# A change to a kernel

A Trainium2 kernel in raw Bass. Each change is traced through the code before it is run; then its result is given, and at the end why.

## The inputs

From the reference program:

~~~python
kernel_name = 'mk_macaron_d1_jaxref_r8_949e32'
~~~

The reference program's inputs, by name, type and shape:

~~~text
L0_attn_x: float32 [1, 2048, 128]
L0_attn_W_attn: float32 [128, 384]
L0_attn_b_attn: float32 [384]
L0_attn_W_proj: float32 [128, 128]
L0_attn_b_proj: float32 [128]
L0_ffn_wqkv: float32 [2, 128, 1536]
L0_ffn_q_scale: float32 [2, 64]
L0_ffn_k_scale: float32 [2, 64]
L0_ffn_wo: float32 [2, 512, 128]
L0_ffn_ln_g: float32 [2, 128]
L0_ffn_ln_b: float32 [2, 128]
L0_ffn_w1: float32 [2, 128, 682]
L0_ffn_b1: float32 [2, 682]
L0_ffn_w2: float32 [2, 341, 128]
L0_ffn_b2: float32 [2, 128]
~~~

## The kernel

This version passes the check below. Parts that the changes do not touch are left out, as marked.

~~~python
from contextlib import ExitStack
import numpy as np
import concourse.bass as bass
from concourse import mybir
F32 = mybir.dt.float32
F32R = mybir.dt.float32r
BF16 = mybir.dt.bfloat16
ALU = mybir.AluOpType
ACT = mybir.ActivationFunctionType
AX_X = mybir.AxisListType.X
P = 128
T = 2048
C = 128
NT = T // P
LN_EPS = 1e-5
MASKED = -1.0e30
DEPTH = 2
HEADS, DH, WINDOW = 8, 64, 64
INNER = HEADS * DH
HID = int(C * 4 * 2 / 3)
CH = [(0, 128), (128, 128), (256, HID - 256)]
NC_ = len(CH)
QK_SCALE = 8.0
# ... lines 24 to 26 left out
HG = H2 // NG
NQ = T // 512
MROW = 24
def past(eng, sem, value):
    if isinstance(value, int) and value <= 0:
        return
    eng.wait_ge(sem, value)
def steps(eng, first, last):
    with eng.Fori(first // 2, last // 2) as pair:
        for slot in range(2):
            yield 2 * pair + slot, slot
def groups(eng):
    yield 0
    with eng.Fori(1, NT // 4) as g:
        yield g
def tiles(eng, n=NT):
    for i in range(2):
# ... lines 44 to 50 stand in the diff
        nc.vector.bn_aggr(K.mv[:, i, :], K.st6[:, i, :]).then_inc(S["ln_aggr"], 1)
    dve.wait_ge(S["ln_aggr"], 16 * (n + 1))
    nc.vector.tensor_scalar(K.vare[:, :], K.mv[:, :, 1], LN_EPS, None, ALU.add).then_inc(S["ln_var"], 1)
# ... lines 54 to 60 stand in the diff
    act.wait_ge(S["ln_var"], n + 1)
    nc.scalar.activation(K.sd[:, :], K.vare[:, :], ACT.Sqrt).then_inc(S["ln_sd"], 1)
class Keep:
    def __init__(self, nc, stack):
        def sb(name, shape, dt=F32):
            return stack.enter_context(nc.sbuf_tensor(name, shape, dt))
        self.x = sb("x_tok", [P, NT, C])
        self.y = sb("y_tok", [P, NT, C])
        self.ident = sb("ident", [P, P])
        self.identb = sb("identb", [P, P], BF16)
        self.st6 = sb("st6", [P, NT, 6])
        self.mv = sb("mv", [P, NT, 2])
        self.vare = sb("vare", [P, NT])
        self.sd = sb("sd", [P, NT])
        self.rstd = sb("rstd", [P, NT])
    def rstd_at(self, i):
        return self.rstd[:, :].rearrange("p (i o) -> p i o", o=1)[:, i, :]
def ffn_block(nc, K, S, dram, which):
    with ExitStack() as stack:
        def sb(name, shape, dt=F32):
            return stack.enter_context(nc.sbuf_tensor(f"{name}_{which}", shape, dt))
        qk = sb("qk", [P, NT, 2 * INNER])
        v = sb("v", [P, NT + 1, HEADS, DH + 1])
        rc = sb("rc", [P, NT, 2, DH // 2])
        rs = sb("rs", [P, NT, 2, 2, DH // 2])
        wqkv = sb("wqkv", [P, 3 * INNER])
        wo = sb("wo", [P, INNER // P, C])
        w1 = sb("w1", [P, 2 * HID])
        w2 = sb("w2", [P, NC_, C])
        b1 = sb("b1", [P, 2 * NC_])
# ... lines 91 to 107 stand in the diff
        oT = sb("oT", [P, INNER // P, P])
# ... lines 109 to 123 stand in the diff
            return ap[:, 6:8, 0:4 * (DH + 1)].rearrange("p b (h d) -> p b h d", d=DH + 1)
        block = stack.enter_context(nc.Block())
        @block.sync
        def _(sp):
            def load_qkv(l, L):
                past(sp, S["qkv"], 16 * L)
                past(sp, S["qk_out"], 16 * L)
                sp.dma_start(wqkv[:, :], dram["wqkv"][l]).then_inc(S["w_qkv"], 16)
                sp.dma_start(qks[:, 0, :], dram["q_scale"][l:l + 1, :].partition_broadcast(P)
                             .rearrange("p o d -> p (o d)")).then_inc(S["w_qkv"], 16)
                sp.dma_start(qks[:, 1, :], dram["k_scale"][l:l + 1, :].partition_broadcast(P)
                             .rearrange("p o d -> p (o d)")).then_inc(S["w_qkv"], 16)
            def load_wo(l, L):
                past(sp, S["wo_mm"], 16 * L)
                sp.dma_start(wo[:, :, :], dram["wo"][l].rearrange("(b p) n -> p b n", p=P)).then_inc(S["w_o"], 16)
            def load_mlp(l, L):
                past(sp, S["w2_mm"], 4 * L)
                past(sp, S["gelu"], 12 * L)
                past(sp, S["gate"], 12 * L)
                col = lambda ap: ap.rearrange("(p o) -> p o", o=1)
                sp.dma_start(w1[:, :], dram["w1"][l]).then_inc(S["w_mlp"], 16)
                sp.dma_start(lng[:, :], col(dram["ln_g"][l])).then_inc(S["w_mlp"], 16)
                sp.dma_start(lnb[:, :], col(dram["ln_b"][l])).then_inc(S["w_mlp"], 16)
                for c, (h0, hc) in enumerate(CH):
                    sp.dma_start(w2[0:hc, c, :], dram["w2"][l, h0:h0 + hc, :]).then_inc(S["w_mlp"], 16)
                    for half in range(2):
                        sp.dma_start(b1[0:hc, half * NC_ + c:half * NC_ + c + 1],
                                     col(dram["b1"][l, half * HID + h0:half * HID + h0 + hc])
# ... lines 152 to 161 stand in the diff
            sp.dma_start(maskf[:, :, :], dram["local_mask"]).then_inc(S["consts"], 16)
            sp.dma_start(rc[:, :, :, :], dram["rope_c"]).then_inc(S["rope_in"], 16)
            sp.dma_start(rs[:, :, :, :, :], dram["rope_s"]).then_inc(S["rope_in"], 16)
            load_qkv(0, DEPTH * which)
            load_wo(0, DEPTH * which)
            load_mlp(0, DEPTH * which)
            for l in range(DEPTH):
                L = DEPTH * which + l
                sp.wait_ge(S["v_out"], 16 * (L + 1))
                if l + 1 < DEPTH:
                    load_qkv(l + 1, L + 1)
                if l == 0:
                    sp.wait_ge(S["v_ones"], 2 * (which + 1))
# ... lines 175 to 185 stand in the diff
            if which == 1:
                sp.wait_ge(S["x_ffn"], which + 1)
                sp.dma_start(dram["out"].rearrange("(i p) c -> p i c", p=P), K.x[:, :, :]).then_inc(S["stored"], 16)
                sp.wait_ge(S["stored"], 16)
        @block.gpsimd
# ... lines 191 to 196 stand in the diff
                    pool.wait_ge(S["rope_in"], 32 * (which + 1))
                for g in groups(pool):
                    pool.wait_ge(S["inv_norm"], 4 * L + g + 1)
                    for j in range(4):
                        i, p = 4 * g + j, j % 2
                        nc.gpsimd.tensor_tensor(
                            qk[:, i].rearrange("p (h d) -> p h d", d=DH),
                            qk[:, i].rearrange("p (h d) -> p h d", d=DH),
                            ss[:, i].rearrange("p (h o) -> p h o", o=1).broadcast_to((P, 2 * HEADS, DH)),
                            ALU.mult).then_inc(S["unit"], 1)
                        pool.wait_ge(S["unit"], 16 * L + i + 1)
                        past(pool, S["rot"], 16 * L + i - 1)
                        nc.gpsimd.tensor_tensor(
# ... lines 210 to 224 stand in the diff
            for l in range(DEPTH):
                L = DEPTH * which + l
                nc.vector.memset(yT[C // 2:C, 0:1], 0.0).then_inc(S["first_zero"], 1)
                dve.wait_ge(S["w_qkv"], 48 * (L + 1))
                for g in groups(dve):
                    for j in range(4):
                        i, p = 4 * g + j, j % 2
                        dve.wait_ge(S["squares"], 16 * L + i + 1)
                        nc.vector.tensor_reduce(ss[:, i], sq[:, p].rearrange("p (h d) -> p h d", d=DH),
                                                AX_X, ALU.add).then_inc(S["sumsq"], 1)
                        dve.wait_ge(S["qkv"], 16 * L + i + 1)
                        nc.vector.tensor_tensor(
                            qk[:, i].rearrange("p (z h d) -> p z h d", z=2, d=DH),
                            ps[:, 2 * p:2 * p + 2].rearrange("p z (h d) -> p z h d", d=DH),
                            qks[:, :, :].rearrange("p z (o d) -> p z o d", o=1).broadcast_to((P, 2, HEADS, DH)),
                            ALU.mult).then_inc(S["qk_out"], 1)
                    four = slice(4 * g, 4 * g + 4) if isinstance(g, int) else bass.ds(4 * g, 4)
# ... lines 242 to 246 left out
                    nc.vector.reciprocal(nrm4[:, :, :], nrm4[:, :, :]).then_inc(S["norm_over"], 1)
                    dve.wait_ge(S["norm_over"], 4 * L + g + 1)
                    nc.vector.tensor_scalar(ss[:, four], nrm4[:, :, :], 1.0, None, ALU.mult).then_inc(S["inv_norm"], 1)
                def rotate(i, p):
                    dve.wait_ge(S["cos_part"], 16 * L + i + 1)
                    past(dve, S["rot"], 16 * L + i)
                    for z in range(2):
                        half = qk[:, i, z * INNER:(z + 1) * INNER].rearrange("p (h a d) -> p h a d", a=2, d=DH // 2)
                        nc.vector.tensor_tensor(
                            tb[:, z * INNER:(z + 1) * INNER].rearrange("p (h a d) -> p h a d", a=2, d=DH // 2)[:, :, ::-1, :],
                            half,
                            rs[:, i, z].rearrange("p (o a) d -> p o a d", o=1).broadcast_to((P, HEADS, 2, DH // 2)),
                            ALU.mult).then_inc(S["sin_part"], 1)
# ... lines 260 to 262 left out
                    nc.vector.tensor_tensor(qk2[:, p], ta[:, p], tb[:, :], ALU.add).then_inc(S["rot"], 1)
                def soften(i, p):
# ... lines 265 to 269 left out
                    nc.vector.tensor_tensor(
                        prob[:, p], scores,
                        mx[:, p].rearrange("p (h o) -> p h o", o=1).broadcast_to((P, HEADS, P)),
                        ALU.subtract).then_inc(S["less_max"], 1)
                def normalize(i, p):
                    dve.wait_ge(S["pv"], 16 * L + i + 1)
                    nc.vector.reciprocal(
                        rsum[:, p].rearrange("p (b h o) -> p b h o", b=2, o=1),
                        o_bank(ps)[:, :, :, DH:]).then_inc(S["row_sum"], 1)
                    dve.wait_ge(S["row_sum"], 16 * L + i + 1)
                    past(dve, S["otr"], 16 * L + i)
                    nc.vector.tensor_tensor(
                        ot[:, :].rearrange("p (b h d) -> p b h d", b=2, d=DH), o_bank(ps)[:, :, :, 0:DH],
                        rsum[:, p].rearrange("p (b h o) -> p b h o", b=2, o=1).broadcast_to((P, 2, 4, DH)),
                        ALU.mult).then_inc(S["o_norm"], 1)
# ... lines 285 to 290 stand in the diff
                    if not isinstance(i, int) or 2 <= i:
                        add_attn(i - 2)
                    if not isinstance(i, int) or i + 2 < NT:
# ... lines 294 to 299 stand in the diff
                    step(i, i)
                for i, p in steps(dve, 2, NT - 2):
# ... lines 302 to 333 stand in the diff
                    past(dve, S["w2_mm"], 4 * L + g - 1)
                    for c, (_, hc) in enumerate(CH):
                        u = NC_ * g + c
                        dve.wait_ge(S["gelu"], 12 * L + u + 1)
                        nc.vector.scalar_tensor_tensor(
                            out=hid[0:hc, g % 2, c, :], in0=ps[0:hc, 2 * (u % 2), :], scalar=b1[0:hc, c:c + 1],
                            in1=gel[0:hc, u % 2, :], op0=ALU.add, op1=ALU.mult).then_inc(S["gate"], 1)
# ... lines 341 to 343 left out
            dve.wait_ge(S["y_mlp"], 4 * DEPTH * (which + 1))
            nc.vector.scalar_tensor_tensor(
                out=K.x[:, :, :].rearrange("p i c -> p (i c)"), in0=K.y[:, :, :].rearrange("p i c -> p (i c)"),
                scalar=0.5, in1=K.x[:, :, :].rearrange("p i c -> p (i c)"),
                op0=ALU.mult, op1=ALU.add).then_inc(S["x_ffn"], 1)
        @block.scalar
        def _(act):
            ln_scalar(act, nc, K, S, 2 * which)
            for l in range(DEPTH):
                L = DEPTH * which + l
                def out_y(g):
                    n = 512 if g + 1 < NT // 4 else 511
                    act.wait_ge(S["tp"], 4 * L + g + 1)
                    nc.scalar.copy(yT[0:64, 512 * g:512 * g + 512], ps[0:64, 6 + g % 2, :]).then_inc(S["ht"], 1)
                    nc.scalar.copy(yT[64:P, 512 * g + 1:512 * g + 1 + n], ps[64:P, 6 + g % 2, 0:n]).then_inc(S["ht"], 1)
                def out_qkv(g):
                    for j in range(4):
# ... lines 361 to 363 left out
                        nc.scalar.activation(sq[:, p], ps[:, 2 * p:2 * p + 2].rearrange("p b n -> p (b n)"),
                                             ACT.Square).then_inc(S["squares"], 1)
                        nc.scalar.copy(v[:, i + 1, :, 0:DH],
                                       ps[:, 4 + p].rearrange("p (h d) -> p h d", d=DH)).then_inc(S["v_out"], 1)
                    four = slice(4 * g, 4 * g + 4) if isinstance(g, int) else bass.ds(4 * g, 4)
                    act.wait_ge(S["sumsq"], 16 * L + 4 * g + 4)
                    nc.scalar.activation(nrm[:, four], ss[:, four], ACT.Sqrt).then_inc(S["norms"], 1)
                act.wait_ge(S["v_ones"], 2 * (which + 1))
                out_y(0)
                out_y(1)
                for g in groups(act):
                    out_qkv(g)
                    if isinstance(g, int):
                        out_y(2)
                        out_y(3)
# ... lines 379 to 385 stand in the diff
                    past(act, S["pv"], 16 * L + i)
                    nc.scalar.copy(pt[:, :, :], ps[:, 4:6].rearrange("p b (h t) -> p (b h) t", t=P)).then_inc(S["pt"], 1)
                def out_ot(i):
                    act.wait_ge(S["otr"], 16 * L + i + 1)
                    past(act, S["wo_mm"], 16 * L + i)
                    nc.scalar.copy(oT[:, :, :], ps[:, 0].rearrange("p (b t) -> p b t", t=P)).then_inc(S["ot"], 1)
# ... lines 392 to 394 left out
                def step(i, p):
                    if not isinstance(i, int) or 2 <= i:
                        out_ot(i - 2)
                    if not isinstance(i, int) or 1 <= i <= NT:
                        out_pt(i - 1, 1 - p)
                    if not isinstance(i, int) or i + 1 < NT:
                        out_turned(i + 1, 1 - p, 1)
                    if not isinstance(i, int) or i < NT:
                        exps(i, p)
                    if not isinstance(i, int) or i + 1 < NT:
# ... lines 405 to 407 left out
                for i in range(2):
                    step(i, i)
                for i, p in steps(act, 2, NT - 2):
                    step(i, p)
# ... lines 412 to 424 stand in the diff
                    for c, (_, hc) in enumerate(CH):
                        u = NC_ * g + c
                        act.wait_ge(S["w1_mm"], 12 * L + u + 1)
                        past(act, S["gate"], 12 * L + u - 1)
                        nc.scalar.activation(gel[0:hc, u % 2, :], ps[0:hc, 2 * (u % 2) + 1, :], ACT.Gelu,
# ... lines 430 to 443 stand in the diff
                    mm.then_inc(S["tp"], 1)
                def project(i):
                    p = i % 2
                    pe.wait_ge(S["ht"], 8 * L + 2 * (i // 4 + 1))
                    past(pe, S["qk_out"], 16 * L + i - 1)
                    past(pe, S["squares"], 16 * L + i - 1)
                    past(pe, S["v_out"], 16 * L + i - 1)
                    for z in range(3):
                        bank = 2 * p + z if z < 2 else 4 + p
# ... lines 453 to 467 stand in the diff
                    for b in range(4):
                        mm = nc.tensor.transpose(ps[:, 1, b * P:(b + 1) * P],
                                                 qk2[:, p, (4 + b) * P:(5 + b) * P], K.ident[:, :])
                    mm.then_inc(S["tk"], 1)
                def turn_q(i, p):
                    past(pe, S["qt"], 16 * L + i)
                    past(pe, S["y_attn"], 16 * L + i - 2)
                    for b in range(4):
                        mm = nc.tensor.transpose(ps[:, 0, b * P:(b + 1) * P], qk2[:, p, b * P:(b + 1) * P],
                                                 K.ident[:, :])
                    mm.then_inc(S["tq"], 1)
                def score(i, p):
# ... lines 480 to 499 stand in the diff
                    pe.wait_ge(S["exps"], 16 * L + i + 1)
                    past(pe, S["pt"], 16 * L + i)
                    for h in range(HEADS):
                        mm = nc.tensor.transpose(ps[:, 4 + h // 4, (h % 4) * P:(h % 4 + 1) * P],
                                                 prob[:, p, h, :], K.ident[:, :])
                    mm.then_inc(S["ptr"], 1)
                def weigh(i, p, heads, v_staged):
                    if heads[0] == 0:
                        pe.wait_ge(S["pt"], 16 * L + i + 1)
                        pe.wait_ge(S["v_stage"][p], v_staged)
                        past(pe, S["o_norm"], 16 * L + i)
                    for h in heads:
                        out = o_bank(ps)[:, h // 4, h % 4, :]
                        s = 4 * (h % 2) + h // 2
                        nc.tensor.matmul(out[0:64], pt[:, s, 0:64], ve[:, p, h, :], start=True, stop=True)
# ... lines 515 to 517 left out
                def turn_o(i, q_out):
                    pe.wait_ge(S["o_norm"], 16 * L + i + 1)
                    pe.wait_ge(S["qt"], q_out)
                    for b in range(4):
                        mm = nc.tensor.transpose(ps[:, 0, b * P:(b + 1) * P], ot[:, b * P:(b + 1) * P], K.ident[:, :])
                    mm.then_inc(S["otr"], 1)
                def output(i):
                    pe.wait_ge(S["ot"], 16 * L + i + 1)
                    for b in range(4):
                        mm = nc.tensor.matmul(ps[:, 0, 0:C], oT[:, b, :], wo[:, b, :], start=(b == 0), stop=(b == 3))
                    mm.then_inc(S["wo_mm"], 1)
                def step(i, p, v_staged):
                    static = isinstance(i, int)
# ... lines 531 to 546 left out
                pe.wait_ge(S["w_o"], 16 * (L + 1))
                turn_k(0, 0)
                turn_q(0, 0)
                for i in range(2):
                    step(i, i, 48 * (8 * L + 1))
                with pe.Fori(1, NT // 2 - 1) as pair:
                    for p in range(2):
                        step(2 * pair + p, p, 48 * (pair + (8 * L + p)))
# ... lines 555 to 564 stand in the diff
                    past(pe, S["y_mlp"], 4 * L + g - 1)
                    for j in range(4):
                        for c, (_, hc) in enumerate(CH):
                            rows = hc + (c == NC_ - 1)
                            mm = nc.tensor.matmul(ps[:, 4 + g % 2, j * P:(j + 1) * P],
                                                  hid[0:rows, g % 2, c, j * P:(j + 1) * P], w2[0:rows, c, :],
                                                  start=(c == 0), stop=(c == NC_ - 1))
                    mm.then_inc(S["w2_mm"], 1)
# ... lines 573 to 582 stand in the diff
                        for half in range(2):
                            mm = nc.tensor.matmul(ps[0:hc, 2 * (u % 2) + half, :],
                                                  w1[:, half * HID + h0:half * HID + h0 + hc],
                                                  hT[:, 512 * g:512 * g + 512], start=True, stop=True)
# ... lines 587 to 594 stand in the diff
    return 4 * (WORK[n][0] + 1)
def max_units(n):
    c = WORK[n][0]
    return [(j, h, part) for j in range(4) for h in range(HG) for part in range(c + 1)]
def max_share(n, k):
    units, before = max_units(n), key_steps(n - 1)
    over = before - (3 if before > 4 else 2)
# ... lines 602 to 605 left out
def causal_block(nc, K, S, dram):
    with ExitStack() as stack:
        def sb(name, shape, dt=F32):
            return stack.enter_context(nc.sbuf_tensor(f"c_{name}", shape, dt))
# ... lines 610 to 612 left out
        kT = sb("kT", [P, NG, T], F32R)
        qmT = sb("qmT", [P, 2, HG, 512], F32R)
        qT = sb("qT", [P, 2, HG, 512], F32R)
        own = sb("own", [P, HG])
        pr = sb("pr", [P, 2, HG, 512])
        watt = sb("watt", [P, 3 * C])
        batt = sb("batt", [P, 3 * C])
        wproj = sb("wproj", [P, C])
        bproj = sb("bproj", [P, C])
# ... lines 622 to 631 left out
        hi = kT[:, NG - 1, T - 1024:T].rearrange("p (i n) -> p i n", i=4)
# ... lines 633 to 638 left out
        ps = stack.enter_context(nc.psum_tensor("c_ps", [P, 8, 512], F32))
# ... lines 640 to 642 left out
        block = stack.enter_context(nc.Block())
        @block.sync
        def _(sp):
# ... lines 646 to 650 left out
            sp.dma_start(own[:, :], dram["own"]).then_inc(S["c_in"], 16)
# ... lines 652 to 654 left out
        def _(pool):
# ... lines 656 to 662 left out
            for g in range(NT // 4):
                pool.wait_ge(S["c_sin"], 2 * (g + 1))
                qk = raw[:, g % 2, :, 0:2 * C].rearrange("p i (m d) -> p i m d", d=4)
                nc.gpsimd.tensor_tensor(
                    qk, qk, r2c[:, 4 * g:4 * g + 4].rearrange("p i (o d) -> p i o d", o=1).broadcast_to((P, 4, 64, 4)),
                    ALU.mult).then_inc(S["c_cos"], 1)
            nc.gpsimd.tensor_tensor(
                K.x[:, :, :], K.x[:, :, :],
                bproj[:, :].rearrange("p (o c) -> p o c", o=1).broadcast_to((P, NT, C)), ALU.add).then_inc(S["c_xb"], 1)
        @block.vector
        def _(dve):
# ... lines 674 to 677 left out
            def biased(g):
# ... lines 679 to 681 left out
                nc.vector.tensor_tensor(
                    raw[:, g % 2], ps[:, 0:4, 0:3 * C],
                    batt[:, :].rearrange("p (o n) -> p o n", o=1).broadcast_to((P, 4, 3 * C)),
                    ALU.add).then_inc(S["c_biased"], 1)
            def sine(g):
                dve.wait_ge(S["c_biased"], g + 1)
                past(dve, S["c_rot"], g)
                for a in range(2):
                    halves = raw[:, g % 2, :, 0:2 * C].rearrange("p i (h a d) -> p i h a d", a=2, d=4)
                    nc.vector.tensor_tensor(
# ... lines 692 to 694 left out
                        ALU.mult).then_inc(S["c_sin"], 1)
            def parts(g):
                dve.wait_ge(S["c_cos"], g + 1)
                qk = raw[:, g % 2, :, 0:2 * C]
                dve.wait_ge(S["c_sin"], 2 * (g + 1))
                nc.vector.tensor_tensor(qk, qk, cb[:, :, :], ALU.add).then_inc(S["c_rot"], 1)
                dve.wait_ge(S["c_rot"], g + 1)
                past(dve, S["c_ks"], g)
                nc.vector.tensor_copy(hi[:, :, :], qk).then_inc(S["c_hi"], 1)
                dve.wait_ge(S["c_hi"], g + 1)
                for z, out in ((0, qs[:, 4 * g:4 * g + 4, :, 16:24]), (1, ks[:, 4 * g:4 * g + 4, :, 8:16])):
                    nc.vector.tensor_tensor(out, slots(qk[:, :, z * C:(z + 1) * C]),
                                            slots(hi[:, :, z * C:(z + 1) * C].bitcast(F32)),
                                            ALU.subtract).then_inc(S["c_lo"], 1)
# ... lines 709 to 714 left out
            def finish_max(n):
# ... lines 716 to 721 left out
                nc.vector.tensor_scalar(neg[:, :], m16[:, :], -1.0, None, ALU.mult).then_inc(S["c_neg"], 1)
# ... lines 723 to 728 left out
                nc.vector.tensor_tensor(qs[:, 4 * c:4 * c + 4, HG * g:HG * (g + 1), MROW + 1],
                                        neg[:, :].rearrange("p (j h) -> p j h", h=HG), high,
                                        ALU.subtract).then_inc(S["c_mlo"], 1)
# ... lines 732 to 735 left out
            def finish_out(n):
# ... lines 737 to 740 left out
                nc.vector.reciprocal(rsum[:, :, :], by_head[:, :, :, D2]).then_inc(S["c_rsum"], 1)
                dve.wait_ge(S["c_rsum"], n + 1)
                nc.vector.tensor_tensor(
# ... lines 744 to 746 left out
                    ALU.mult).then_inc(S["c_o"], 1)
# ... lines 748 to 771 left out
            for b in range(4):
                dve.wait_ge(S["c_proj"], b + 1)
                xb = K.x[:, 4 * b:4 * b + 4].rearrange("p i c -> p (i c)")
                nc.vector.tensor_tensor(xb, xb, ps[:, 2 + b % 2, :], ALU.add).then_inc(S["x_attn"], 1)
        @block.scalar
        def _(act):
            ln_scalar(act, nc, K, S, 1)
            act.wait_ge(S["c_zero"], 5)
            def out_y(g):
                act.wait_ge(S["c_tp"], g + 1)
                past(act, S["c_qkv"], g)
                nc.scalar.copy(yT, ps[:, 4 + g % 2, :]).then_inc(S["c_ht"], 1)
            out_y(0)
            for g in range(NT // 4):
# ... lines 786 to 789 left out
                nc.scalar.copy(vv[:, four, :, 0:D2], slots(raw[:, g % 2, :, 2 * C:])).then_inc(S["c_v"], 1)
                act.wait_ge(S["c_hi"], g + 1)
                high = hi[:, :, :].bitcast(F32)
                for a in range(2):
                    nc.scalar.copy(qs[:, four, :, D2 * a:D2 * (a + 1)], slots(high[:, :, 0:C])).then_inc(S["c_qs"], 1)
# ... lines 795 to 799 left out
            for u in range(4 * NG):
                act.wait_ge(S["c_kt_tp"], u + 1)
                nc.scalar.copy(kT[:, u // 4, 512 * (u % 4):512 * (u % 4) + 512], ps[:, u % 4, :]).then_inc(S["c_kt"], 1)
            def spread(n, heads, out, turned, done):
                act.wait_ge(turned, n + 1)
                for h in heads:
                    nc.scalar.activation(out[:, n % 2, h], ps[:, MISC], ACT.Identity,
                                         scale=own[:, h:h + 1]).then_inc(done, 1)
# ... lines 808 to 813 left out
            def exps(n, kt, pair):
# ... lines 815 to 820 left out
                nc.scalar.activation(pr[:, step % 2, 2 * pair:2 * pair + 2, off:],
                                     ps[:, 2 * (unit % 2):2 * (unit % 2) + 2, off:], ACT.Exp,
                                     scale=float(D2) ** -0.5).then_inc(S["c_exp"], 1)
# ... lines 824 to 839 left out
            for b in range(4):
                act.wait_ge(S["c_ot_tp"], b + 1)
                past(act, S["c_proj"], b - 1)
                nc.scalar.copy(oT[:, b % 2], ps[:, b % 2]).then_inc(S["c_ot"], 1)
        @block.tensor
        def _(pe):
            def turn(g):
                pe.wait_ge(S["ln_y"], 16 + 4 * (g + 1))
                past(pe, S["c_ht"], g - 1)
                for j in range(4):
                    mm = nc.tensor.transpose(ps[:, 4 + g % 2, P * j:P * (j + 1)], K.y[:, 4 * g + j], K.ident[:, :])
                mm.then_inc(S["c_tp"], 1)
# ... lines 852 to 904 left out
            def weigh(n, kt):
# ... lines 906 to 911 left out
                for h in range(HG):
                    mm = nc.tensor.matmul(ps[SLOT * h:SLOT * (h + 1), ACC, off:], vv[:, kt, HG * g + h, :],
                                          pr[:, step % 2, h, off:], start=(kt == 0), stop=(kt >= 4 * c),
                                          skip_group_check=True)
                mm.then_inc(S["c_pv"], 1)
            def turn_acc(n):
                pe.wait_ge(S["c_acc"], n + 1)
                for j in range(4):
                    mm = nc.tensor.transpose(ps[:, MISC, P * j:P * (j + 1)], acc[:, P * j:P * (j + 1)], K.ident[:, :])
# ... lines 921 to 930 left out
            for n in range(1, len(WORK) + 1):
# ... lines 932 to 935 left out
                for kt in range(last + 1):
                    share = max_share(n, kt) if n < len(WORK) else []
# ... lines 938 to 942 left out
                    score_pair(n - 1, kt, 0)
                    if n >= 2 and kt == 1:
                        turn_acc(n - 2)
                    max_lot(1)
                    if n + 1 < len(WORK) and kt == mid:
                        past(pe, S["c_o"], n - 1)
                        turn_queries(n + 1, S["c_qm_tp"])
                    if n < len(WORK) and kt == last:
# ... lines 951 to 955 left out
                    score_pair(n - 1, kt, 1)
                    max_lot(2)
                    if kt >= 1:
                        weigh(n - 1, kt - 1)
# ... lines 960 to 965 left out
            for b in range(4):
                past(pe, S["c_ot"], b - 1)
                for j in range(4):
                    mm = nc.tensor.transpose(ps[:, b % 2, P * j:P * (j + 1)], o[:, 4 * b + j, :], K.ident[:, :])
# ... lines 970 to 976 left out
def build(nc, dram):
    with ExitStack() as stack:
        K = Keep(nc, stack)
        S = {name: stack.enter_context(nc.semaphore(name)) for name in SEMS.split()}
        S["v_stage"] = [stack.enter_context(nc.semaphore(f"v_stage{p}")) for p in range(2)]
        ffn_block(nc, K, S, dram, 0)
        causal_block(nc, K, S, dram)
# ... lines 984 to 993 stand in the diff
def constants():
    f = np.float32
    t = np.arange(T, dtype=f)
    half = np.arange(0, DH, 2, dtype=f)
    inv = (f(1.0) / np.power(f(10000.0), half / f(DH), dtype=f)).astype(f)
    freq = t[:, None] * inv[None, :]
    base = (half + f(0.4 * DH)) / f(1.4 * DH)
    power = (t - f(T // 2)) / f(WINDOW // 2)
    scale = np.power(base[None, :], power[:, None], dtype=f)
    c, s = np.cos(freq), np.sin(freq)
    cq, sq = f(QK_SCALE) * (c * scale), f(QK_SCALE) * (s * scale)
    ck, sk = c / scale, s / scale
    by_tile = lambda a: np.ascontiguousarray(a.reshape(NT, P, *a.shape[1:]).swapaxes(0, 1).astype(f))
    rope_c = by_tile(np.stack([cq, ck], 1))
    rope_s = by_tile(np.stack([np.stack([sq, -sq], 1), np.stack([sk, -sk], 1)], 1))
    r = np.arange(P)[:, None]
    k = np.arange(P)[None, :]
    w, q = r // 64, r % 64
# ... lines 1012 to 1018 stand in the diff
    causal = np.stack([np.where(k > r, MASKED, 0.0), np.where(r > k, MASKED, 0.0)], 1).astype(f)
    return {"ident": np.eye(P, dtype=f), "local_mask": local, "rope_c": rope_c, "rope_s": rope_s,
            "own": (r // SLOT == np.arange(HG)[None, :]).astype(f), "rope2_c": by_tile(c2), "rope2_s": by_tile(np.stack([-s2, s2], 1)), "causal_mask": causal}
_INS = {"x": "L0_attn_x", "W_attn": "L0_attn_W_attn", "b_attn": "L0_attn_b_attn", "W_proj": "L0_attn_W_proj",
# ... lines 1023 to 1025 left out
def kernel(**inputs):
# ... lines 1027 to 1030 left out
    given = {short: np.ascontiguousarray(inputs[name]) for short, name in _INS.items()}
    given["x"] = given["x"].reshape(T, C)
# ... lines 1033 to 1035 left out
    dram["out"] = nc.dram_tensor("out_0", (T, C), F32, kind="ExternalOutput").ap()
    build(nc, dram)
    r = _run(nc, [arrays], core_ids=[0])
    return r.results[0]["out_0"].reshape(1, T, C)
~~~

## The check

Each version is built for the chip and then run in the instruction-level simulator with its race detector on. The run must end, and the outputs must be finite and agree with the reference within bounds. A version can fail by a data race, a semaphore race, a deadlock, NaN or inf, wrong values, a read of memory that it has not written, or a refusal by the build. The simulator fills memory that was never written with NaN and refuses most reads of bytes that still belong to an earlier tile.

## Change 1, to the kernel above

~~~diff
--- before.py
+++ after.py
@@ -44,7 +44,7 @@
         yield i, i
     yield from steps(eng, 2, n)
 def ln_vector(dve, nc, K, S, n):
-    for i, _ in steps(dve, 0, NT):
+    for i in range(NT):
         nc.vector.bn_stats(K.st6[:, i, :], K.x[:, i, :]).then_inc(S["ln_stat"], 1)
     dve.wait_ge(S["ln_stat"], 16 * (n + 1))
     for i in range(NT):
@@ -54,7 +54,7 @@
     dve.wait_ge(S["ln_sd"], n + 1)
     nc.vector.reciprocal(K.rstd[:, :], K.sd[:, :]).then_inc(S["ln_rstd"], 1)
     dve.wait_ge(S["ln_rstd"], n + 1)
-    for i, p in tiles(dve):
+    for i in range(NT):
         nc.vector.tensor_scalar(K.y[:, i, :], K.x[:, i, :], K.mv[:, i, 0:1], K.rstd_at(i),
                                 ALU.subtract, ALU.mult).then_inc(S["ln_y"], 1)
 def ln_scalar(act, nc, K, S, n):
@@ -91,17 +91,24 @@
         lng = sb("lng", [P, 1])
         lnb = sb("lnb", [P, 1])
         qks = sb("qks", [P, 2, DH])
-        maskf = sb("maskf", [P, 2, P])
-        mask = sb("mask", [P, NT, P], BF16)
+        maskf = sb("maskf", [P, 3, P])
+        mask = sb("mask", [P, 3, P], BF16)
         ss = sb("ss", [P, NT, 2 * HEADS])
         nrm = sb("nrm", [P, NT, 2 * HEADS])
+        st = sb("st", [P, 2, 2, NT, 6])
+        mvh = sb("mvh", [P, 2, NT, 2])
+        vareh = sb("vareh", [P, 2, NT])
+        sdh = sb("sdh", [P, 2, NT])
+        rstdh = sb("rstdh", [P, 2, NT])
+        zrow = sb("zrow", [1, C])
+        zn = sb("zn", [1, C])
         nrm4 = sb("nrm4", [P, 4, 2 * HEADS])
         mx = sb("mx", [P, 2, HEADS])
         rsum = sb("rsum", [P, 2, HEADS])
         ta = sb("ta", [P, 2, 2 * INNER])
         tb = sb("tb", [P, 2 * INNER])
         qk2 = sb("qk2", [P, 2, 2 * INNER])
-        qkt = sb("qkt", [P, 2, 2 * INNER // P, P])
+        qkt = sb("qkt", [P, 4 * INNER])
         sS = sb("sS", [P, 2 * HEADS * P])
         pt = sb("pt", [P, HEADS, P])
         ot = sb("ot", [P, INNER])
@@ -109,15 +116,16 @@
         vs = sb("vs", [P, 2, HEADS, DH + 1])
         ve = sb("ve", [P, 2, HEADS, DH + 1])
         ps = stack.enter_context(nc.psum_tensor(f"ps_{which}", [P, 8, 512], F32))
-        hs = sS[:, :].rearrange("p (i c) -> p i c", c=C)
         prob = sS[:, :].rearrange("p (s h k) -> p s h k", s=2, h=HEADS)
-        sq = qkt[:, :, :, :].rearrange("p s b t -> p s (b t)")
+        sq = qkt[:, :].rearrange("p (s n) -> p s n", s=2)
+        qt = qkt[:, 0:2 * INNER].rearrange("p (s b t) -> p s b t", s=2, b=INNER // P)
+        kt = qkt[:, 2 * INNER:].rearrange("p (b s t) -> p b s t", s=2, b=INNER // P)
         yT = sS[:, :]
-        late = qk[:, :, :].rearrange("p i n -> p (i n)")[:, NT * 2 * INNER - T - 4352:]
+        late = qk[:, :, :].rearrange("p i n -> p (i n)")[:, NT * 2 * INNER - T - 4608:]
         hT = late[:, 0:T]
         hid = late[:, T:T + 2 * NC_ * 512].rearrange("p (s c t) -> p s c t", s=2, c=NC_)
         gel = late[:, T + 3072:T + 4096].rearrange("p (s t) -> p s t", s=2)
-        hn = late[:, T + 4096:T + 4352].rearrange("p (s t) -> p s t", s=2)
+        hn = late[:, T + 4096:T + 4608].rearrange("p (s t) -> p s t", s=4)
         def qk_view(ap):
             return ap.rearrange("p (z m d) -> p z m d", z=2, d=DH // 2)
         def o_bank(ap):
@@ -152,10 +160,10 @@
                                      ).then_inc(S["w_mlp"], 16)
                 hc = CH[-1][1]
                 sp.dma_start(w2[hc:hc + 1, NC_ - 1, :], dram["b2"][l:l + 1, :]).then_inc(S["w_mlp"], 16)
-            def shift():
-                sp.dma_start(hs[:, :, 0:C // 2], K.y[:, :, 0:C // 2]).then_inc(S["shifted"], 16)
-                sp.dma_start(hs[1:P, :, C // 2:C], K.y[0:P - 1, :, C // 2:C]).then_inc(S["shifted"], 16)
-                sp.dma_start(hs[0:1, 1:NT, C // 2:C], K.y[P - 1:P, 0:NT - 1, C // 2:C]).then_inc(S["shifted"], 16)
+            def exchange():
+                for out, src in ((st[1:P, 0, 1], st[0:P - 1, 1, 1]), (st[0:1, 0, 1, 1:], st[P - 1:P, 1, 1, :NT - 1]),
+                                 (st[0:P - 1, 1, 0], st[1:P, 0, 0]), (st[P - 1:P, 1, 0, :NT - 1], st[0:1, 0, 0, 1:])):
+                    sp.dma_start(out, src).then_inc(S["exchanged"], 16)
             if which == 0:
                 sp.dma_start(K.x[:, :, :], dram["x"].rearrange("(i p) c -> p i c", p=P)).then_inc(S["x_in"], 16)
                 sp.dma_start(K.ident[:, :], dram["ident"]).then_inc(S["consts"], 16)
@@ -175,11 +183,11 @@
                 for i, p in tiles(sp):
                     past(sp, S["pv"], 16 * L + i - 1)
                     sp.dma_start(vs[:, p], v[:, i + 1]).then_inc(S["v_stage"][p], 16)
-                    sp.dma_start(ve[0:64, p], v[0:64, i + 1]).then_inc(S["v_stage"][p], 16)
-                    sp.dma_start(ve[64:P, p], v[64:P, i]).then_inc(S["v_stage"][p], 16)
-                sp.wait_ge(S["y_attn"], 16 * (L + 1))
-                sp.wait_ge(S["shift_zero"], L + 1)
-                shift()
+                    own, before = (slice(64, P), slice(0, 64)) if p else (slice(0, 64), slice(64, P))
+                    sp.dma_start(ve[own, p], v[0:64, i + 1]).then_inc(S["v_stage"][p], 16)
+                    sp.dma_start(ve[before, p], v[64:P, i]).then_inc(S["v_stage"][p], 16)
+                sp.wait_ge(S["h_stat"], 32 * (L + 1))
+                exchange()
                 if l + 1 < DEPTH:
                     load_wo(l + 1, L + 1)
                     load_mlp(l + 1, L + 1)
@@ -191,6 +199,8 @@
         def _(pool):
             nc.gpsimd.memset(v[:, 1:, :, DH:], 1.0).then_inc(S["v_ones"], 1)
             nc.gpsimd.memset(v[:, 0], 0.0).then_inc(S["v_ones"], 1)
+            nc.gpsimd.memset(zrow[:, :], 0.0).then_inc(S["st_zero"], 1)
+            nc.gpsimd.memset(st[:, :, :, :, :], 0.0).then_inc(S["st_zero"], 1)
             for l in range(DEPTH):
                 L = DEPTH * which + l
                 if l == 0:
@@ -210,15 +220,15 @@
                             qk_view(ta[:, p]), qk_view(qk[:, i]),
                             rc[:, i].rearrange("p z (o d) -> p z o d", o=1).broadcast_to((P, 2, 16, DH // 2)),
                             ALU.mult).then_inc(S["cos_part"], 1)
+                pool.wait_ge(S["rot"], 16 * (L + 1))
+                nc.gpsimd.memset(hid[64:P, :, NC_ - 1, :], 1.0).then_inc(S["hid_ones"], 1)
         @block.vector
         def _(dve):
             dve.wait_ge(S["x_in"], 16)
             dve.wait_ge(S["consts"], 32 + 16 * which)
             if which == 0:
                 nc.vector.tensor_copy(K.identb[:, :], K.ident[:, :]).then_inc(S["const_b"], 1)
-            nc.vector.tensor_copy(mask[:, 0, :], maskf[:, 0, :]).then_inc(S["const_b"], 1)
-            nc.vector.tensor_copy(
-                mask[:, 1:, :], maskf[:, 1:2, :].broadcast_to((P, NT - 1, P))).then_inc(S["const_b"], 1)
+            nc.vector.tensor_copy(mask[:, :, :], maskf[:, :, :]).then_inc(S["const_b"], 1)
             if which == 1:
                 dve.wait_ge(S["x_attn"], 4)
             ln_vector(dve, nc, K, S, 2 * which)
@@ -285,6 +295,11 @@
                 def add_attn(i):
                     dve.wait_ge(S["wo_mm"], 16 * L + i + 1)
                     nc.vector.tensor_tensor(K.y[:, i], K.y[:, i], ps[:, 0, 0:C], ALU.add).then_inc(S["y_attn"], 1)
+                def half_stats(i):
+                    dve.wait_ge(S["y_attn"], 16 * L + i + 1)
+                    for z in range(2):
+                        nc.vector.bn_stats(st[:, z, z, i, :], K.y[:, i, z * C // 2:(z + 1) * C // 2]
+                                           ).then_inc(S["h_stat"], 1)
                 def step(i, p):
                     if not isinstance(i, int) or i < NT:
                         soften(i, p)
@@ -294,6 +309,11 @@
                         rotate(i + 2, p)
                     if not isinstance(i, int) or 1 <= i <= NT:
                         normalize(i - 1, 1 - p)
+                    if not isinstance(i, int) or 2 <= i:
+                        half_stats(i - 2)
+                if l == 0:
+                    dve.wait_ge(S["st_zero"], 2 * (which + 1))
+                    nc.vector.bn_stats(st[0:1, 0, 1, 0, :], zrow[:, 0:C // 2]).then_inc(S["st_first"], 1)
                 rotate(0, 0)
                 rotate(1, 1)
                 for i in range(2):
@@ -302,32 +322,34 @@
                     step(i, p)
                 for i in range(NT - 2, NT + 2):
                     step(i, i % 2)
-                dve.wait_ge(S["y_attn"], 16 * (L + 1))
-                nc.vector.memset(hs[0:1, 0, C // 2:C], 0.0).then_inc(S["shift_zero"], 1)
-                nc.vector.memset(hid[64:P, :, NC_ - 1, :], 1.0).then_inc(S["hid_ones"], 1)
-                dve.wait_ge(S["hid_ones"], L + 1)
-                dve.wait_ge(S["shifted"], 48 * (L + 1))
-                for i, _ in steps(dve, 0, NT):
-                    nc.vector.bn_stats(K.st6[:, i, :], hs[:, i, :]).then_inc(S["h_stat"], 1)
-                dve.wait_ge(S["h_stat"], 16 * (L + 1))
-                for i in range(NT):
-                    nc.vector.bn_aggr(K.mv[:, i, :], K.st6[:, i, :]).then_inc(S["h_aggr"], 1)
-                dve.wait_ge(S["h_aggr"], 16 * (L + 1))
-                nc.vector.tensor_scalar(K.vare[:, :], K.mv[:, :, 1], LN_EPS, None, ALU.add).then_inc(S["h_var"], 1)
+                dve.wait_ge(S["exchanged"], 64 * (L + 1))
+                dve.wait_ge(S["st_first"], which + 1)
+                for z in range(2):
+                    for i in range(NT):
+                        nc.vector.bn_aggr(mvh[:, z, i, :], st[:, z, :, i, :]).then_inc(S["h_aggr"], 1)
+                dve.wait_ge(S["h_aggr"], 32 * (L + 1))
+                nc.vector.tensor_scalar(vareh[:, :, :], mvh[:, :, :, 1], LN_EPS, None, ALU.add).then_inc(S["h_var"], 1)
                 dve.wait_ge(S["h_sd"], L + 1)
-                nc.vector.reciprocal(K.rstd[:, :], K.sd[:, :]).then_inc(S["h_rstd"], 1)
+                nc.vector.reciprocal(rstdh[:, :, :], sdh[:, :, :]).then_inc(S["h_rstd"], 1)
                 dve.wait_ge(S["h_rstd"], L + 1)
                 def norm_group(g):
                     for i in range(4 * g, 4 * g + 4):
-                        past(dve, S["h_tp"], 16 * L + i - 1)
-                        nc.vector.tensor_scalar(hn[:, i % 2, :], hs[:, i, :], K.mv[:, i, 0:1], K.rstd[:, i:i + 1],
-                                                ALU.subtract, ALU.mult).then_inc(S["h_norm"], 1)
+                        past(dve, S["h_tp"], 16 * L + i - 3)
+                        for z in range(2):
+                            cols = slice(z * C // 2, (z + 1) * C // 2)
+                            nc.vector.tensor_scalar(hn[:, i % 4, cols], K.y[:, i, cols], mvh[:, z, i, 0:1],
+                                                    rstdh[:, z, i:i + 1], ALU.subtract, ALU.mult
+                                                    ).then_inc(S["h_norm"], 1)
                 def add_mlp(g):
                     dve.wait_ge(S["w2_mm"], 4 * L + g + 1)
                     yg = K.y[:, 4 * g:4 * g + 4].rearrange("p i c -> p (i c)")
                     nc.vector.tensor_tensor(yg, yg, ps[:, 4 + g % 2, :], ALU.add).then_inc(S["y_mlp"], 1)
                 dve.wait_ge(S["w_mlp"], 208 * (L + 1))
                 norm_group(0)
+                past(dve, S["h_first_tp"], L)
+                nc.vector.tensor_scalar(zn[:, :], zrow[:, :], mvh[0:1, 0, 0, 0:1], rstdh[0:1, 0, 0:1],
+                                        ALU.subtract, ALU.mult).then_inc(S["h_first"], 1)
+                dve.wait_ge(S["hid_ones"], L + 1)
                 for g in range(NT // 4):
                     if g + 1 < NT // 4:
                         norm_group(g + 1)
@@ -379,7 +401,7 @@
                 def out_turned(i, p, z):
                     act.wait_ge(S["tq" if z == 0 else "tk"], 16 * L + i + 1)
                     past(act, S["scores"], 16 * L + i)
-                    nc.scalar.copy(qkt[:, p, 4 * z:4 * z + 4], ps[:, z].rearrange("p (c t) -> p c t", t=P)
+                    nc.scalar.copy(kt[:, :, p, :] if z else qt[:, p], ps[:, z].rearrange("p (c t) -> p c t", t=P)
                                    ).then_inc(S["qt" if z == 0 else "kt"], 1)
                 def out_pt(i, p):
                     act.wait_ge(S["ptr"], 16 * L + i + 1)
@@ -412,13 +434,19 @@
                 for i in range(NT - 2, NT + 2):
                     step(i, i % 2)
                 act.wait_ge(S["h_var"], L + 1)
-                nc.scalar.activation(K.sd[:, :], K.vare[:, :], ACT.Sqrt).then_inc(S["h_sd"], 1)
+                nc.scalar.activation(sdh[:, :, :], vareh[:, :, :], ACT.Sqrt).then_inc(S["h_sd"], 1)
                 act.wait_ge(S["w_mlp"], 208 * (L + 1))
                 def out_ht(g):
                     act.wait_ge(S["h_tp"], 16 * L + 4 * g + 4)
-                    nc.scalar.activation(hT[:, 512 * g:512 * g + 512], ps[:, 6 + g % 2, :], ACT.Identity,
-                                         bias=lnb[:, :], scale=lng[:, :]).then_inc(S["hT"], 1)
+                    n = 512 if g + 1 < NT // 4 else 511
+                    nc.scalar.activation(hT[0:64, 512 * g:512 * g + 512], ps[0:64, 6 + g % 2, :], ACT.Identity,
+                                         bias=lnb[0:64, :], scale=lng[0:64, :]).then_inc(S["hT"], 1)
+                    nc.scalar.activation(hT[64:P, 512 * g + 1:512 * g + 1 + n], ps[64:P, 6 + g % 2, 0:n], ACT.Identity,
+                                         bias=lnb[64:P, :], scale=lng[64:P, :]).then_inc(S["hT"], 1)
                 out_ht(0)
+                act.wait_ge(S["h_first_tp"], L + 1)
+                nc.scalar.activation(hT[64:P, 0:1], ps[64:P, 5, 0:1], ACT.Identity,
+                                     bias=lnb[64:P, :], scale=lng[64:P, :]).then_inc(S["hT_first"], 1)
                 for g in range(NT // 4):
                     if g + 1 < NT // 4:
                         out_ht(g + 1)
@@ -430,14 +458,15 @@
                                              bias=b1[0:hc, NC_ + c:NC_ + c + 1]).then_inc(S["gelu"], 1)
         @block.tensor
         def _(pe):
-            pe.wait_ge(S["const_b"], 3 + 2 * which)
+            pe.wait_ge(S["const_b"], 2 + which)
             for l in range(DEPTH):
                 L = DEPTH * which + l
-                def turn(g):
-                    if l == 0:
+                def turn(L, g):
+                    if L % DEPTH == 0:
                         pe.wait_ge(S["ln_y"], 32 * which + 4 * (g + 1))
                     else:
-                        pe.wait_ge(S["y_mlp"], 4 * L)
+                        pe.wait_ge(S["y_mlp"], 4 * (L - 1) + g + 1)
+                        pe.wait_ge(S["hT"], 8 * L)
                     past(pe, S["ht"], 8 * L + 2 * (g - 1))
                     for j in range(4):
                         mm = nc.tensor.transpose(ps[:, 6 + g % 2, j * P:(j + 1) * P], K.y[:, 4 * g + j], K.ident[:, :])
@@ -453,15 +482,18 @@
                         mm = nc.tensor.matmul(ps[:, bank, :], yT[:, P * i:P * (i + 1)],
                                               wqkv[:, INNER * z:INNER * (z + 1)], start=True, stop=True)
                     mm.then_inc(S["qkv"], 1)
-                turn(0)
-                turn(1)
+                if l == 0:
+                    turn(L, 0)
+                    turn(L, 1)
+                else:
+                    pe.wait_ge(S["y_mlp"], 4 * L)
                 pe.wait_ge(S["w_qkv"], 48 * (L + 1))
                 pe.wait_ge(S["first_zero"], L + 1)
                 for i in range(NT):
                     project(i)
                     if i == 1:
-                        turn(2)
-                        turn(3)
+                        turn(L, 2)
+                        turn(L, 3)
                 def turn_k(i, p):
                     pe.wait_ge(S["rot"], 16 * L + i + 1)
                     past(pe, S["kt"], 16 * L + i)
@@ -480,20 +512,20 @@
                     pe.wait_ge(S["kt"], 16 * L + i + 1)
                     pe.wait_ge(S["qt"], 16 * L + i + 1)
                     past(pe, S["less_max"], 16 * L + i)
+                    variant = (1 if p else 2) if not isinstance(i, int) or i else 0
                     for b in range(2):
                         nc.tensor.matmul(
                             ps[:, 2 + b].rearrange("p (h k) -> p h k", k=P), K.identb[:, :],
-                            mask[:, i].rearrange("p (o k) -> p o k", o=1).broadcast_to((P, 4, P)),
+                            mask[:, variant].rearrange("p (o k) -> p o k", o=1).broadcast_to((P, 4, P)),
                             start=True, stop=False, skip_group_check=True)
                     for h in range(HEADS):
                         r, b = DH * (h % 2), h // 2
                         out = ps[:, 2 + h % 2, b * P:(b + 1) * P]
-                        nc.tensor.matmul(out[0:64, 0:64], qkt[r:r + DH, p, b, 0:64], qkt[r:r + DH, p, 4 + b, 0:64],
+                        windows = kt[r:r + DH, b].rearrange("p s (w t) -> p (s w) t", w=2)
+                        nc.tensor.matmul(out[0:64, :].rearrange("p (w t) -> p w t", w=2), qt[r:r + DH, p, b, 0:64],
+                                         windows[:, 1:3] if p else windows[:, 0:4:3],
                                          start=False, stop=True, skip_group_check=True)
-                        nc.tensor.matmul(out[0:64, 64:P], qkt[r:r + DH, p, b, 0:64],
-                                         qkt[r:r + DH, 1 - p, 4 + b, 64:P],
-                                         start=False, stop=True, skip_group_check=True)
-                        mm = nc.tensor.matmul(out[64:P, :], qkt[r:r + DH, p, b, 64:P], qkt[r:r + DH, p, 4 + b, :],
+                        mm = nc.tensor.matmul(out[64:P, :], qt[r:r + DH, p, b, 64:P], kt[r:r + DH, b, p, :],
                                               start=False, stop=True, skip_group_check=True)
                     mm.then_inc(S["scores"], 1)
                 def turn_p(i, p):
@@ -555,10 +587,10 @@
                 for i in range(NT - 2, NT + 2):
                     step(i, i % 2, 48 * (8 * L + min(i - 1, NT - 1) // 2 + 1))
                 def turn_h(g):
-                    past(pe, S["hT"], 4 * L + g - 1)
+                    past(pe, S["hT"], 8 * L + 2 * (g - 1))
                     for i in range(4 * g, 4 * g + 4):
-                        pe.wait_ge(S["h_norm"], 16 * L + i + 1)
-                        nc.tensor.transpose(ps[:, 6 + g % 2, (i % 4) * P:(i % 4 + 1) * P], hn[:, i % 2, :],
+                        pe.wait_ge(S["h_norm"], 32 * L + 2 * i + 2)
+                        nc.tensor.transpose(ps[:, 6 + g % 2, (i % 4) * P:(i % 4 + 1) * P], hn[:, i % 4, :],
                                             K.ident[:, :]).then_inc(S["h_tp"], 1)
                 def down(g):
                     pe.wait_ge(S["gate"], 12 * L + NC_ * (g + 1))
@@ -573,10 +605,13 @@
                 pe.wait_ge(S["w_mlp"], 208 * (L + 1))
                 pe.wait_ge(S["y_attn"], 16 * (L + 1))
                 turn_h(0)
+                pe.wait_ge(S["h_first"], L + 1)
+                nc.tensor.transpose(ps[:, 5, 0:1], zn[:, :], K.ident[0:1, 0:1]).then_inc(S["h_first_tp"], 1)
                 for g in range(NT // 4):
                     if g + 1 < NT // 4:
                         turn_h(g + 1)
-                    pe.wait_ge(S["hT"], 4 * L + g + 1)
+                    pe.wait_ge(S["hT"], 8 * L + 2 * (g + 1))
+                    pe.wait_ge(S["hT_first"], L + 1)
                     for c, (h0, hc) in enumerate(CH):
                         u = NC_ * g + c
                         past(pe, S["gate"], 12 * L + u - 1)
@@ -587,8 +622,10 @@
                         mm.then_inc(S["w1_mm"], 1)
                         if c == 0 and g >= 1:
                             down(g - 1)
+                if l + 1 < DEPTH:
+                    turn(L + 1, 0)
+                    turn(L + 1, 1)
                 down(NT // 4 - 1)
-                pe.wait_ge(S["y_mlp"], 4 * (L + 1))
 CHUNKS = (0, 2, 3, 1)
 WORK = [(c, g) for c in CHUNKS for g in range(NG)]
 def key_steps(n):
@@ -984,10 +1021,10 @@
         ffn_block(nc, K, S, dram, 1)
 SEMS = """first_zero x_in consts rope_in const_b x_attn x_ffn stored
 ln_stat ln_aggr ln_var ln_sd ln_rstd ln_y
-w_qkv w_o w_mlp shift_zero shifted v_ones
+w_qkv w_o w_mlp exchanged v_ones st_zero st_first
 tp ht qkv squares v_out sumsq qk_out norms norm_max norm_over inv_norm
 unit cos_part sin_part rot tq tk qt kt scores row_max less_max exps ptr pt pv row_sum o_norm otr ot wo_mm y_attn
-hid_ones h_stat h_aggr h_var h_sd h_rstd h_norm h_tp hT w1_mm gelu gate w2_mm y_mlp
+hid_ones h_first h_first_tp hT_first h_stat h_aggr h_var h_sd h_rstd h_norm h_tp hT w1_mm gelu gate w2_mm y_mlp
 c_in c_zero c_bias c_ys c_tp c_ht c_qkv c_biased c_cos c_sin c_rot c_hi c_qs c_ks c_lo c_v
 c_kt_tp c_kt c_qm_tp c_qm c_mx c_max c_mfin c_neg c_neghi c_mrow c_mlo c_q_tp c_q
 c_st c_exp c_pv c_acc c_acc_tp c_rsum c_o c_ot_tp c_ot c_proj c_xb"""
@@ -1012,7 +1049,9 @@
     i = 64 * w + q
     j = np.where((w == 0) & (k >= 64), k - P, k)
     banned = (j > i) | (j < i - WINDOW)
-    local = np.stack([np.where(banned | (j < 0), MASKED, 0.0), np.where(banned, MASKED, 0.0)], 1).astype(f)
+    even = np.where(banned, MASKED, 0.0)
+    odd = np.where(w == 0, np.roll(even, 64, axis=1), even)
+    local = np.stack([np.where(banned | (j < 0), MASKED, 0.0), odd, even], 1).astype(f)
     frac = (f(2.0) * np.arange(D2 // 2, dtype=f)) / f(D2)
     ang = t[:, None] / np.power(f(1250.0), frac, dtype=f)[None, :]
     c2, s2 = np.cos(ang), np.sin(ang)
~~~

### Trace

1. The hunks in order.
- `ln_vector`: two `Fori` loops become `range(NT)`.
- Buffers: `mask`/`maskf` take 3 variants; `st`, `mvh`, `vareh`, `sdh`, `rstdh`, `zrow`, `zn` are new; `qkt` is flat with views `sq`, `qt`, `kt`; `hs` is gone; `late` grows to T+4608 and `hn` has 4 slots.
- SP: `shift` becomes `exchange` (4 DMAs, `exchanged`); `ve` halves swap for odd p.
- Pool: memsets of `zrow`, `st` (`st_zero`) and of `hid` (`hid_ones`).
- DVE: one mask copy, `half_stats`, `st_first`, 32 `bn_aggr`, two-half `norm_group`, `zn`.
- ACT: `kt`/`qt` outputs, shifted `out_ht`, `hT_first`.
- PE: `const_b` count, `turn(L, g)`, merged score matmul, `zn` transpose into bank 5, next layer's turns before the last `down`.
- Semaphore names and host masks.

2. Layer norm loops. `ln_stat` still rises by 16 per call and `ln_y` by 16; `rstd_at(i)` accepts an int. Same instructions, unrolled.

3. Space. Per partition: qk 65536, v 35360, rc+rs 12288, weights and b1 12480, lng, lnb, qks 520, masks 2304, ss+nrm 2048, st, mvh, vareh/sdh/rstdh, zrow, zn 3200, nrm4/mx/rsum 384, ta/tb/qk2 20480, qkt 8192, sS 8192, pt/ot/oT 8192, vs+ve 8320, Keep 17856: about 205352 bytes. Against about 208 KiB (212992) some 7.6 KB remain, and the net growth is only about 384 bytes.

4. Mask count. For which=0 DVE increments `const_b` twice, for which=1 once more; PE waits for 2, then 3. `maskf` is [P,3,P] and `local` stacks three on axis 1. Counts and shapes match.

5. Are scores, mask and values in one key order? `windows` orders slot-0 halves as 0,1 and slot-1 halves as 2,3. Even p: `0:4:3` gives own first half, then the previous tile's second half; `even` has `j = k - P` for k>=64, and `ve[0:64]` is own, `ve[64:P]` previous. Odd p: `1:3` gives slot 0 second half (previous), then slot 1 first half (own); `odd` rolls by 64 for w==0, and `own = slice(64, P)`. Variants: i=0 gives 0, i=1 gives 1, a loop pair gives 2 and 1. Rows 64:P use own keys and `vs` throughout. The orders agree.

6. At i=0 slot 1 of `kt` has no key yet. Those bytes are `sq[:, 1]`, which is exactly `kt`'s 1024 columns, written by ACT at odd tiles; they are finite and variant 0 masks them. `out_turned(1)` waits for `scores` >= 16L+1 before it overwrites that slot. At tile i the same wait means score(i-1), the last reader of i-2's keys, is complete.

7. Statistics exchange. `half_stats(i-2)` runs for i=2..17, so tiles 0..15, two increments each: SP's `h_stat` >= 32(L+1) is all of them. Each waits for `y_attn` 16L+i+1, covering the same-engine read after write. The DMAs read [0,0] and [1,1] and write [0,1] and [1,0], so they do not overlap. Token t takes t-1's second half, with partition 0 taking P-1 of the previous tile; the reverse direction matches. Missing cells: st[0,0,1,0] is written by the zero row's `bn_stats` after `st_zero` >= 2(which+1); st[P-1,1,0,NT-1] stays zero from the memset, count 0 beside a count of 64, so its aggregate should stay finite, and its normalized value is not copied because n=511 drops that column.

8. Could layer 1's `half_stats` overwrite `st` under layer 0's DMAs? DVE has waited for `exchanged` >= 64(L+1), all four complete. Layer 1's DMAs overwrite cells that layer 0's `bn_aggr` read, but DVE passed `h_aggr` >= 32(L+1) before the later `h_stat` increments.

9. Normalization. z=0 uses own-first plus previous-second; z=1 uses own-second plus next-first, which is row t+1's statistic. `out_ht` puts partitions 64:P one column right. Group 0 writes 1..512, group 3 writes 1537..2047, and `hT_first` writes column 0. The w1 matmul of g needs column 512g from group g-1, covered by `hT` >= 8L+2(g+1). `hn` slot i%4 needs `h_tp` 16L+i-3, which is tile i-4. `h_norm` 32L+2i+2 is both halves of tile i.

10. The `zn` transpose: [1,128] with identity [1,1] gives [128,1] in bank 5. The bank's previous reader, `out_pt`, is behind PE's `y_attn` wait through pt, pv and o_norm. Its next writer, `down(1)`, follows PE's `hT_first` wait, so ACT has read it. `zn` itself is rewritten only after `h_first_tp` >= L. DVE had already waited for `zrow` through `st_zero`.

11. `hid` ones on Pool: `late` starts at 9728, so it covers tiles 9.5 to 15 of `qk`. The wait `rot` >= 16(L+1) follows all cosine and sine reads. Gates come after DVE's `hid_ones` >= L+1, so the ones in rows 64..84 are overwritten in the right order. Layer 1's memset comes after its own `rot`, long after layer 0's `down`.

12. Early turns, with the end-of-layer wait removed. `turn(L+1, 0)` waits for `y_mlp` 4L+1 and `hT` 8(L+1): K.y group 0 is final and banks 6 and 7 are read out. Does it deadlock before `down(3)`? y_mlp 4L+2 needs `down(1)`, issued at g=2. The exact place of `add_mlp` is left out, but no printed earlier DVE wait needs `down(3)`: the gate wait is 4L+g-1, at most 4L+2. ACT's `out_y` writes `yT` = `sS`, whose only other content, `prob`, was consumed before the MLP; the `hs` reads are gone. At l=1 PE waits for `y_mlp` >= 4L before project writes banks 0..5, so the last `add_mlp` and gates have finished. Turns 2 and 3 wait for `ht` 8L+2 and 8L+4, from out_y(0) and out_y(1), which ACT issues first.

13. The first-MLP chain: DVE normalizes group 0 and writes `zn`; PE turns group 0 and transposes `zn`; ACT runs out_ht(0), then `hT_first`; PE's w1 proceeds. Pool's `hid_ones` depends only on `rot`. No cycle appears.

14. Every place closes. The riskiest access is the early turn into banks 6 and 7, closed by `pe.wait_ge(S["hT"], 8 * L)` with its `y_mlp` wait; the remaining doubt is the count-zero aggregate, whose result is discarded as long as it is finite. The forecast is a pass.

Verdict before the run: it passes the check (chance of passing: 85 in 100).

### Result

The version produced NaN or inf.

~~~text
NonfiniteError: mvh_0 has 1 nan elements, 0.0244140625%
~~~

## Trying a fix

The message reports 1 NaN element in `mvh_0`, 0.0244140625%, which is 1 of 4096: the size of the variance view `mvh[:, :, :, 1]`, 128 × 2 × 16, read by the `vareh` instruction in the first block. One statistics cell has no producer: `exchange` fills `st[P - 1:P, 1, 0, :NT - 1]`, and `half_stats` writes only matching halves. So `st[P-1, 1, 0, NT-1]` keeps the added memset's zeros, counts included. It is the first record for `bn_aggr`; combining its two empty parts first likely divides zero by zero. Step 7 names the cell but wrongly expects a finite aggregate. A repair can put a finite record with nonzero counts there. Changing the memset value reaches both blocks without an access starting at partition 127; every other cell is overwritten, including the zero-row cell.

~~~diff
--- before.py
+++ after.py
@@ -201,5 +201,5 @@
             nc.gpsimd.memset(v[:, 0], 0.0).then_inc(S["v_ones"], 1)
             nc.gpsimd.memset(zrow[:, :], 0.0).then_inc(S["st_zero"], 1)
-            nc.gpsimd.memset(st[:, :, :, :, :], 0.0).then_inc(S["st_zero"], 1)
+            nc.gpsimd.memset(st[:, :, :, :, :], 1.0).then_inc(S["st_zero"], 1)
             for l in range(DEPTH):
                 L = DEPTH * which + l
~~~

With every field of the lone record at 1.0, its counts are nonzero and its aggregate is finite with a positive variance. The shifted copy of 511 columns drops the value normalized with it, so no output depends on the choice. No count, wait or space total changes. The remaining risk is a second fault in the MLP part, which the first run did not reach; a pass is expected. Chance of passing: 85 in 100.

The patched version passed the check.

The passing run confirms that a memset of 1.0 removes the NaN and that no second fault of this check lay behind it; the patched version was not run on a chip. The patch cures the fault and gives up no overlap and no part of the change. The division by zero inside `bn_aggr` stays an inference, and no other hunk was tested alone. The code shows no other cell of `st` to mend.

## Why change 1 failed

The deciding rule is that a record of zeros, counts included, does not aggregate to a finite value here. It comes from the message together with the repair. Before the change, `bn_stats` read whole shifted rows in `hs`, so no record lacked data.

Chip harm is unclear: the runs show only the simulator's `bn_aggr`.

The trace in hindsight. Step 7 found the exact cell but closed it wrongly: "count 0 beside a count of 64, so its aggregate should stay finite". That took the total count as the only divisor. A combination taken record by record, or inside a record, can meet an empty count first.

The same step leaned on "its normalized value is not copied". That drop happens only at `out_ht`; before it, `tensor_scalar` reads the variance.

Step 14's "Every place closes" is false for this cell. It carried "as long as it is finite" as a remaining doubt and still forecast a pass at 85.

The waits that steps 8, 10 and 12 rely on are unchanged in the patched version, which passed.

To carry over. Where a change aggregates statistics records, list every record that keeps only a placeholder and check that the placeholder aggregates to finite values; zeros did not here. A result that is discarded later is still checked when an instruction such as `tensor_scalar` reads it on the way.
